# A change to a kernel

A Trainium2 kernel in raw Bass. Each change is traced through the code before it is run; then its result is given, and at the end why.

## The inputs

From the reference program:

~~~python
kernel_name = 'mk_prb_d1_jaxref_r4_a9d5df'
~~~

The reference program's inputs, by name, type and shape:

~~~text
L0_attn_x: float32 [8, 512, 256]
L0_attn_ln1_g: float32 [256]
L0_attn_ln1_b: float32 [256]
L0_attn_ln2_g: float32 [256]
L0_attn_ln2_b: float32 [256]
L0_attn_att_time_mix: float32 [1, 1, 256]
L0_attn_att_combined_mix: float32 [1, 1, 256]
L0_attn_time_decay: float32 [256]
L0_attn_time_first: float32 [256]
L0_attn_Wk: float32 [256, 256]
L0_attn_Wv: float32 [256, 256]
L0_attn_Wr: float32 [256, 256]
L0_attn_Wo: float32 [256, 256]
L0_attn_ffn_time_mix: float32 [1, 1, 256]
L0_attn_ffn_combined_mix: float32 [1, 1, 256]
L0_attn_Fk: float32 [1024, 256]
L0_attn_Fv: float32 [256, 1024]
L0_attn_Fr: float32 [256, 256]
L0_ffn_norm_weight: float32 [256]
L0_ffn_router_weight: float32 [16, 256]
L0_ffn_router_bias: float32 [16]
L0_ffn_fc1_weight: float32 [16, 1024, 256]
L0_ffn_fc1_bias: float32 [16, 1024]
L0_ffn_fc2_weight: float32 [16, 256, 1024]
L0_ffn_fc2_bias: float32 [16, 256]
~~~

## The kernel

This version passes the check below. Parts that the changes do not touch are left out, as marked.

~~~python
import numpy as np
import concourse.bass as bass
from concourse import mybir
from contextlib import ExitStack
F32, F32R, BF16, I32 = mybir.dt.float32, mybir.dt.float32r, mybir.dt.bfloat16, mybir.dt.int32
U32 = mybir.dt.uint32
ALU, ACT, AX = mybir.AluOpType, mybir.ActivationFunctionType, mybir.AxisListType
P = 128
NSEQ, T, C = 8, 512, 256
N = NSEQ * T
CC = C // P
TT = T // P
NT = N // P
H = 4 * C
HF = H // P
E, F, CAP = 16, 1024, N // 16
FF = F // P
HALVES = CAP // P
SEG = P // E
ROW = C + E
# ... lines 21 to 24 left out
DVE_PASS = 39
(LN1_G, LN1_B, LN2_G, LN2_B, TM1, CM1, TM2, CM2, DECAY, FIRST, NORM_W) = range(11)
# ... lines 27 to 32 left out
def build(nc, x, params, w_proj, w_fk, w_fv, router_w, router_b, fc1, fc1_b, fc2, fc2_b, const, bits_i, bits_f, out):
    rows = nc.dram_tensor("token_rows", (N, ROW), F32).ap()
# ... lines 35 to 37 left out
    with ctx:
        def sb(name, shape, dt=F32):
            return ctx.enter_context(nc.sbuf_tensor(name, shape, dt))
        def sem(name):
            return ctx.enter_context(nc.semaphore(name))
        prm = sb("prm", [P, 11, CC])
# ... lines 44 to 47 left out
        shift1 = sb("shift1", [P, CC])
        shift2 = sb("shift2", [P, CC])
# ... lines 50 to 61 left out
        idx = sb("idx", [P, 2 * E], U32)
        stat = sb("stat", [P, 10, NT])
        st = sb("st", [P, NT, 6])
        st2 = sb("st2", [P, TT, 6])
# ... lines 66 to 87 stand in the diff
            at[0] += n
            assert at[0] <= ARENA, at[0]
            return arena[:, at[0] - n:at[0]]
# ... lines 91 to 97 stand in the diff
        xres, obuf = (take(TT * C).rearrange("p (j c) -> p j c", j=TT) for _ in range(2))
        z2 = x4T.rearrange("p c t -> p (c t)").rearrange("p (j c) -> p j c", j=TT)
        at[0] = 0
        xall = take(NT * C)
# ... lines 102 to 108 stand in the diff
        lt, ex, pt, pm, mt = (take(NT * E) for _ in range(5))
        ph_i, pl_i = (take(NT * E).bitcast(I32) for _ in range(2))
        ph, pl = (take(NT * E // 2).bitcast(BF16) for _ in range(2))
# ... lines 112 to 118 stand in the diff
        idf = take(32).rearrange("p (g k) -> p g k", g=2)
        idr = take(P)[0:2 * E]
        at[0] = 0
        w1 = [zT[:, 0:2048].rearrange("p (c f) -> p c f", c=CC), zT[:, 4096:6144].rearrange("p (c f) -> p c f", c=CC)]
# ... lines 123 to 141 stand in the diff
        z_ready, zT_psum, zT_ready = sem("z_ready"), sem("zT_psum"), sem("zT_ready")
        lg_psum, lg_ready = sem("lg_psum"), sem("lg_ready")
        z_stored = [sem("z_stored0"), sem("z_stored1")]
        lg_stored = [sem("lg_stored0"), sem("lg_stored1")]
        xsel_in = sem("xsel_in")
        x1_ready, u1_ready, xm1_ready, u1_used = sem("x1_ready"), sem("u1_ready"), sem("xm1_ready"), sem("u1_used")
        k_done, r_done, v_done = sem("k_done"), sem("r_done"), sem("v_done")
        ek_ready, th_ready, v_used, th_used = sem("ek_ready"), sem("th_ready"), sem("v_used"), sem("th_used")
# ... lines 150 to 157 stand in the diff
        xres_in, out_stored = sem("xres_in"), sem("out_stored")
        cnt_ready, total_done = sem("cnt_ready"), sem("total_done")
        tok_psum, exp_ready, gates_ready, gates_stored = (sem(n) for n in (
            "tok_psum", "exp_ready", "gates_ready", "gates_stored"))
        sub_ready = sem("sub_ready")
        tail_cnt, tail_psum, onehots_ready, ids_psum = (sem(n) for n in (
            "tail_cnt", "tail_psum", "onehots_ready", "ids_psum"))
# ... lines 165 to 174 stand in the diff
            nc.tensor.matmul(o, wh, xl, start=False, stop=False)
            return nc.tensor.matmul(o, wl, xh, start=False, stop=stop)
        class Chain:
            def __init__(self, eng, s, per_round=()):
                self.eng, self.s, self.base, self.n = eng, s, 0, 0
                self.per_round = list(per_round)
            def step(self, ins):
                self.n += 1
                return ins.then_inc(self.s, 1)
            def join(self, behind=0):
                self.eng.wait_ge(self.s, self.base + (self.n - behind))
            def link(self, ins):
                self.step(ins)
                self.join()
                return ins
            def begin(self):
                self.start, self.base, self.n = self.base + self.n, 0, 0
                self.per, self.i = self.per_round.pop(0), 0
            def round(self, i):
                assert self.i == 0 or self.n == self.per, (self.n, self.per)
                self.base, self.n, self.i = self.start + i * self.per, 0, 1
            def end(self, rounds):
                assert self.n == self.per, (self.n, self.per)
                self.base, self.n = self.start + rounds * self.per, 0
        def after(eng, signal, value):
            if not (isinstance(value, int) and value <= 0):
                eng.wait_ge(signal, value)
        def tell(eng, ins, signal, value):
            ins.then_inc(signal, 1)
            eng.wait_ge(signal, value)
# ... lines 205 to 212 left out
        def pairs(eng, chain, n, body):
            chain.begin()
            for k in range(2):
                chain.round(k)
                body(k, k, True)
            with eng.Fori(1, n // 2) as j:
                for k in range(2):
# ... lines 220 to 225 stand in the diff
            x_t = x.rearrange("(g t p) c -> g p t c", g=4, p=P)
            sp.dma_start(cst[:, :], const).then_inc(const_in, 16)
            sp.dma_start(prm[:, :, :], params).then_inc(const_in, 16)
            for g in range(4):
                sp.dma_start(xall[:, g * 2048:(g + 1) * 2048].rearrange("p (t c) -> p t c", c=C), x_t[g]).then_inc(x_in[g], 16)
            sp.dma_start(rw[:, :, :], router_w).then_inc(router_in, 16)
            sp.dma_start(rb[:, :], router_b).then_inc(router_in, 16)
            sp.dma_start(bit_i[:, :], bits_i).then_inc(router_in, 16)
# ... lines 234 to 240 stand in the diff
                    sp.wait_ge(z_ready, 2 * j + k + 1)
                    sp.dma_start(z_rows[bass.ds(2 * j + k, 1), :, :, 0:C].rearrange("b p j r -> (b p) j r"), zst[k]).then_inc(z_stored[k], 16)
                    sp.wait_ge(lg_ready, 2 * j + k + 1)
                    sp.dma_start(logit_rows[bass.ds(2 * j + k, 1), :, :].rearrange("b e t -> (b e) t"), lgs[k]).then_inc(lg_stored[k], 16)
            for k in range(2):
                sp.wait_ge(lg_stored[k], 16 * NSEQ // 2)
                sp.wait_ge(z_stored[k], 16 * NSEQ // 2)
# ... lines 248 to 252 left out
            with sp.Fori(0, NSEQ - 1) as b:
                sp.wait_ge(out_ready, b + 1)
                sp.dma_start(out_b[bass.ds(b, 1), :, :, :].rearrange("b p j c -> (b p) j c"), obuf).then_inc(out_stored, 16)
                sp.wait_ge(out_stored, 16 * (b + 1))
                sp.dma_start(xres, x_b[bass.ds(b + 1, 1), :, :, :].rearrange("b p j c -> (b p) j c")).then_inc(xres_in, 16)
# ... lines 258 to 266 stand in the diff
            for q in range(TT):
                sp.dma_start(gate_rows[:, q, :, C:ROW],
                             gates[:, q * SEG * E:(q + 1) * SEG * E].rearrange("p (s e) -> p s e", e=E)).then_inc(gates_stored, 16)
            sp.wait_ge(ids_ready, 1)
            ids_v = index_rows.rearrange("(g e) (h l) -> (e h) g l", g=2, l=16)
            for g in range(2):
                sp.dma_start(ids_v[:, g, :], idf[:, g, :]).then_inc(ids_stored, 16)
# ... lines 274 to 331 stand in the diff
            ch.link(A.activation(decay[:, :], decay[:, :], ACT.Exp, scale=-1.0))
            A.activation(first[:, :], prm[:, FIRST, :], ACT.Exp).then_inc(mixing_ready, 1)
            act.wait_ge(router_in, 64)
            def stage_a(b, k, early):
                pair = (K_, V_)[k]
                act.wait_ge(zT_psum, b + 1)
                A.activation(zT_c[:, :, bass.ds(b * T, T)], pair[:, :, :], ACT.Copy).then_inc(zT_ready, 1)
# ... lines 339 to 341 left out
                A.activation(lgs[k], R_[0:E, k, :], ACT.Identity, bias=rb[:, 0:1]).then_inc(lg_ready, 1)
            pairs(act, ch, NSEQ, stage_a)
            def mix_in(b, k):
                for c in range(CC):
                    ch.step(A.activation(x1p[k][:, c, 1:T + 1], zT_c[:, c, bass.ds(b * T, T)], ACT.Identity,
# ... lines 347 to 353 stand in the diff
                A.activation(ek, ek, ACT.Exp).then_inc(ek_ready, 1)
                act.wait_ge(r_done, b + 1)
                after(act, y_ready, b)
                A.activation(th, R_[:, :, :], ACT.Tanh, scale=0.5).then_inc(th_ready, 1)
            def ffn(b):
                act.wait_ge(fr_done, b + 1)
                A.activation(thf, R_[:, :, :], ACT.Tanh, scale=0.5).then_inc(thf_ready, 1)
# ... lines 361 to 372 stand in the diff
                for j in range(TT):
                    last = A.activation(z2[:, j, :], K_[:, j // 2, (j % 2) * C:(j % 2 + 1) * C], ACT.Identity,
                                        scale=sm[:, 5, j:j + 1], bias=sm[:, 6, j:j + 1])
                last.then_inc(z2_ready, 1)
                act.wait_ge(z2T_done, b + 1)
                after(act, x4_ready, b)
                for c in range(CC):
                    last = A.activation(x3p[:, c, 1:T + 1], V_[:, c, :], ACT.Identity,
                                        scale=prm[:, LN2_G, c:c + 1], bias=prm[:, LN2_B, c:c + 1])
                last.then_inc(x3_ready, 1)
# ... lines 383 to 389 stand in the diff
            attention(0)
            mix_in(1, 1)
            norm2(0)
            def one(b, k):
                attention(b)
                last_one = isinstance(b, int)
                if not last_one:
                    act.wait_ge(x2_ready, b)
                    act.wait_ge(xm1_ready, b + 1)
                    mix_in(b + 1, 1 - k)
                ffn(b - 1)
                norm2(b)
            passes(act, ch, one)
# ... lines 403 to 427 stand in the diff
            M = nc.tensor
            pe.wait_ge(const_in, 32)
            def stage_a(b, k, early):
                pair = (K_, V_)[k]
                pe.wait_ge(z_ready, b + 1)
                if not early:
                    pe.wait_ge(zT_ready, b - 1)
                for j in range(TT):
                    for c in range(CC):
                        last = M.transpose(pair[:, c, j * P:(j + 1) * P], zst[k][:, j, c * P:(c + 1) * P], ident)
                last.then_inc(zT_psum, 1)
# ... lines 439 to 443 left out
                for c in range(CC):
                    last = M.matmul(R_[0:E, k, :], rwn[:, c, :], zT_c[:, c, bass.ds(b * T, T)], start=(c == 0), stop=(c == CC - 1))
                last.then_inc(lg_psum, 1)
# ... lines 447 to 451 left out
            def project(w, out_pair, sig):
                for m in range(CC):
                    for c in range(CC):
                        o = slice(m * P, (m + 1) * P)
                        last = product3(out_pair[:, m, :], wproj_h[:, w, c, o], wproj_l[:, w, c, o],
                                        *(v[:, c, :] for v in ((y_h, y_l) if w == 3 else (xm2_h, xm2_l) if w == 4 else (xm1_h, xm1_l))),
                                        start=(c == 0), stop=(c == CC - 1))
                last.then_inc(sig, 1)
            def kvr(b):
                pe.wait_ge(xm1_ready, b + 1)
                after(pe, z2_ready, b)
                project(0, K_, k_done)
                project(2, R_, r_done)
# ... lines 465 to 474 stand in the diff
                    pe.wait_ge(th_ready, b + 2)
                project(4, R_, fr_done)
                for f in range(HF):
                    if f >= 2:
                        pe.wait_ge(relu_done, b * HF + f - 1)
                    elif search and f == 0:
                        pe.wait_ge(ek_ready, b + 2)
                    for c in range(CC):
                        o = slice(f * P, (f + 1) * P)
                        last = product3(K_[:, f % 2, :], wfk_h[:, c, o], wfk_l[:, c, o], xm2_h[:, c, :], xm2_l[:, c, :],
                                        start=(c == 0), stop=(c == CC - 1))
                    last.then_inc(fk_done, 1)
                    if search and f % 2 == 0:
                        step_total(b, f // 2)
                    if f >= 2:
                        hidden_out(b, f - 2)
# ... lines 491 to 497 stand in the diff
                    total().then_inc(total_done, 1)
            def attention_out(b):
                pe.wait_ge(y_ready, b + 1)
                project(3, V_, wo_done)
            def to_tokens(pair, src, sig):
                for j in range(TT):
                    for c in range(CC):
                        last = M.transpose(pair[:, j // 2, (j % 2) * C + c * P:(j % 2) * C + (c + 1) * P],
                                           src[:, c, j * P:(j + 1) * P], ident)
                last.then_inc(sig, 1)
            def x4_tokens(b):
                pe.wait_ge(x4_ready, b + 1)
                pe.wait_ge(thf_ready, b + 1)
                to_tokens(R_, x4T, x4tok)
            def norm2(b):
# ... lines 513 to 516 left out
                for c in range(CC):
                    for j in range(TT):
                        last = M.transpose(V_[:, c, j * P:(j + 1) * P], z2[:, j, c * P:(c + 1) * P], ident)
                last.then_inc(z2T_done, 1)
# ... lines 521 to 533 left out
            for q in range(TT):
                last = M.transpose(K_[:, 0, q * P:(q + 1) * P], xsel[:, q * P:(q + 1) * P], ident)
            last.then_inc(tok_psum, 1)
            pe.wait_ge(tail_cnt, 1)
            M.matmul(V_[:, 0, 0:2], cst[:, BLOCK:BLOCK + P], cnt[:, 0:2], start=True, stop=True)
            M.matmul(V_[:, 0, 4:6], cst[:, TRI:TRI + P], cnt[:, 0:2], start=True, stop=True).then_inc(tail_psum, 1)
            pe.wait_ge(tail_cnt, 2)
            M.matmul(V_[:, 0, 0:1], cst[:, TRI:TRI + P], cnt[:, 0:1], start=True, stop=True).then_inc(tail_psum, 1)
            pe.wait_ge(tail_cnt, 3)
            for q in range(TT):
                last = M.transpose(V_[:, 1, q * P:(q + 1) * P], pos[:, q * P:(q + 1) * P], ident)
            last.then_inc(tail_psum, 1)
            pe.wait_ge(onehots_ready, 1)
            for n in range(NT):
                for g in range(2):
                    lo, hi = (n * E + g * 8) * 16, (n * E + g * 8 + 8) * 16
                    last = M.matmul(O_[:, g, 0:256], onehot[:, lo:hi], place[:, 2 * lo:2 * hi], start=(n == 0), stop=(n == NT - 1))
# ... lines 551 to 592 stand in the diff
                dve.wait_ge(x_in[g], 16)
                for t in range(8 * g, 8 * g + 8):
                    ins = V.bn_stats(st[:, t, :], xall[:, t * C:(t + 1) * C])
            ch.link(ins)
            def moments(s, mean, dif, m2, var, tmp):
                ch.step(V.tensor_tensor(mean, s[:, :, 1], s[:, :, 4], ALU.add))
# ... lines 599 to 604 left out
            V.tensor_scalar(stat[:, 3, :], stat[:, 7, :], EPS, None, ALU.add).then_inc(var_ready, 1)
# ... lines 606 to 608 left out
            V.tensor_scalar(stat[:, 5, :], stat[:, 8, :], EPS, None, ALU.add).then_inc(var2_ready, 1)
# ... lines 610 to 614 left out
            for c in range(CC):
                ins = V.tensor_scalar(rwn[:, c, :], rw[:, c, :], prm[:, NORM_W, c:c + 1], None, ALU.mult)
            ins.then_inc(rwn_ready, 1)
# ... lines 618 to 620 left out
            def stage_a(b, k, early):
# ... lines 622 to 624 left out
                for j in range(TT):
                    t = b * TT + j
                    ins = V.tensor_scalar(zst[k][:, j, :], xall[:, bass.ds(t * C, C)], stat[:, 8, bass.ds(t, 1)],
                                          stat[:, 9, bass.ds(t, 1)], ALU.mult, ALU.add)
                ins.then_inc(z_ready, 1)
            pairs(dve, ch, NSEQ, stage_a)
            dve.wait_ge(proj_in, 16)
            ch.link(V.tensor_scalar(raw_proj[:, 3, :, :], raw_proj[:, 3, :, :], 0.5, None, ALU.mult))
            ch.link(V.tensor_copy(wproj_h[:, :, :, :], raw_proj))
            ch.step(V.tensor_tensor(wproj_l[:, :, :, :], raw_proj, wproj_h[:, :, :, :].bitcast(F32), ALU.subtract))
            dve.wait_ge(fk_in, 16)
# ... lines 636 to 642 stand in the diff
                dve.wait_ge(lg_stored[k], 8 * NSEQ)
            for v in (*x1p, x3p):
# ... lines 645 to 647 left out
            tell(dve, V.memset(bp[:, :, 0:1], 0.0), arena_b, 1)
            dve.wait_ge(xsel_in, 16)
            V.tensor_scalar(junk[:, :], xsel[:, :], 0.0, None, ALU.is_ge, ALU.add, accum_out=cnt[:, 0:1]).then_inc(cnt_ready, 1)
# ... lines 651 to 665 left out
            def mix(b, src, u, shift, cm, hi, lo, ready):
                ch.step(V.scalar_tensor_tensor(xm[:, 0, :], src[:, 0, 0:T], shift[:, 0:1], u[:, 0, :], ALU.mult, ALU.add))
                ch.link(V.scalar_tensor_tensor(xm[:, 1, :], src[:, 1, 0:T], shift[:, 1:2], u[:, 1, :], ALU.mult, ALU.add))
                ch.link(V.scalar_tensor_tensor(xm[:, 1, :], src[:, 1, 2:T + 2], prm[:, cm, 1:2], xm[:, 1, :], ALU.mult, ALU.add))
                ch.link(V.tensor_copy(hi[:, :, :], xm))
                tell(dve, V.tensor_tensor(lo[:, :, :], xm, hi[:, :, :].bitcast(F32), ALU.subtract), ready, b + 1)
            def wkv(b, search):
                dve.wait_ge(k_done, b + 1)
                V.tensor_scalar(ek, K_[:, :, :], K_CLAMP, None, ALU.min).then_inc(clamp_ready, 1)
# ... lines 675 to 704 left out
                after(dve, wo_done, b)
                ch.link(V.tensor_copy(y_h[:, :, :], kv))
                if search:
                    decide(b, 4)
# ... lines 709 to 717 stand in the diff
            def ffn_out(b):
                dve.wait_ge(x4tok, b + 1)
                dve.wait_ge(xres_in, 16 * b + 16)
                tell(dve, V.tensor_tensor(obuf.rearrange("p (a j) c -> p a (j c)", a=2), R_[:, :, :],
                                        xres.rearrange("p (a j) c -> p a (j c)", a=2), ALU.add), out_ready, b + 1)
# ... lines 723 to 725 left out
            def norm2(b):
                dve.wait_ge(x2tok, b + 1)
                after(dve, z2_ready, b)
                for j in range(TT):
                    ins = V.bn_stats(st2[:, j, :], K_[:, j // 2, (j % 2) * C:(j % 2 + 1) * C])
                ch.link(ins)
                moments(st2, sm[:, 0, :], sm[:, 1, :], sm[:, 2, :], sm[:, 3, :], sm[:, 7, :])
                V.tensor_scalar(sm[:, 4, :], sm[:, 3, :], EPS, None, ALU.add).then_inc(v2_ready, 1)
                dve.wait_ge(r2_ready, b + 1)
# ... lines 735 to 741 stand in the diff
            mix1(1, 1)
            residual1(0, 0)
# ... lines 744 to 761 left out
            dve.wait_ge(out_stored, 16 * NSEQ)
# ... lines 763 to 809 left out
            tell(dve, V.tensor_scalar(place_v[:, :, 0, :], place_v[:, :, 0, :], cst[:, PCOL:PCOL + 1], None, ALU.mult), onehots_ready, 1)
            dve.wait_ge(ids_psum, 1)
            for g in range(2):
                ch.link(V.tensor_tensor(diag, O_[:, g, 0:256].rearrange("p (e k) -> p e k", e=8),
                                        cst[:, DIAG:DIAG + 8].unsqueeze(2).to_broadcast([P, 8, 32]), ALU.mult))
                ch.link(V.tensor_reduce(ids[:, g, :], diag.rearrange("p e k -> p k e"), AX.X, ALU.add))
# ... lines 816 to 832 stand in the diff
    A = {k: np.asarray(v) for k, v in inputs.items()}
    a = {k[len("L0_attn_"):]: v for k, v in A.items() if k.startswith("L0_attn_")}
    m = {k[len("L0_ffn_"):]: v for k, v in A.items() if k.startswith("L0_ffn_")}
# ... lines 836 to 879 left out
~~~

## The check

Each version is built for the chip and then run in the instruction-level simulator with its race detector on. The run must end, and the outputs must be finite and agree with the reference within bounds. A version can fail by a data race, a semaphore race, a deadlock, NaN or inf, wrong values, a read of memory that it has not written, or a refusal by the build. The simulator fills memory that was never written with NaN and refuses most reads of bytes that still belong to an earlier tile.

## Change 1, to the kernel above

~~~diff
--- before.py
+++ after.py
@@ -66,22 +66,27 @@
         sm = sb("sm", [P, 8, TT])
         negh = sb("negh", [P, NT])
         junk = sb("junk", [P, T], BF16)
-        hr = [sb(f"hr{i}", [P, T]) for i in range(2)]
-        wproj_h = sb("wproj_h", [P, 5, CC, C], F32R)
-        wproj_l = sb("wproj_l", [P, 5, CC, C], F32R)
-        wfk_h = sb("wfk_h", [P, CC, H], F32R)
-        wfk_l = sb("wfk_l", [P, CC, H], F32R)
-        xm1_h = sb("xm1_h", [P, CC, T], F32R)
-        xm1_l = sb("xm1_l", [P, CC, T], F32R)
-        xm2_h = sb("xm2_h", [P, CC, T], F32R)
-        xm2_l = sb("xm2_l", [P, CC, T], F32R)
-        y_h = sb("y_h", [P, CC, T], F32R)
-        y_l = sb("y_l", [P, CC, T], F32R)
-        wfv = sb("wfv", [P, HF, C])
+        hr, h32 = ([sb(f"{n}{i}", [P, T]) for i in range(2)] for n in ("hr", "h"))
+        ROUNDED = 22528
+        rounded = sb("rounded", [P, ROUNDED], F32R)
+        taken = [0]
+        def round_take(n):
+            taken[0] += n
+            assert taken[0] <= ROUNDED, taken[0]
+            return rounded[:, taken[0] - n:taken[0]]
+        wproj_h, wproj_l = (round_take(5 * CC * C).rearrange("p (w c o) -> p w c o", w=5, c=CC) for _ in range(2))
+        wfk_h, wfk_l = (round_take(CC * H).rearrange("p (c o) -> p c o", c=CC) for _ in range(2))
+        wfv_h, wfv_l = (round_take(HF * C).rearrange("p (f o) -> p f o", f=HF) for _ in range(2))
+        xm1_h, xm1_l, xm2_h, xm2_l, y_h, y_l = (round_take(CC * T).rearrange("p (c t) -> p c t", c=CC) for _ in range(6))
+        h_h, h_l = ([round_take(T) for _ in range(3)] for _ in range(2))
+        taken[0] = 0
+        w1_h, w1_l = ([round_take(CC * F).rearrange("p (c f) -> p c f", c=CC) for _ in range(2)] for _ in range(2))
+        w2_h, w2_l = ([round_take(FF * C).rearrange("p (f d) -> p f d", f=FF) for _ in range(2)] for _ in range(2))
+        xe_h, xe_l = ([round_take(CC * CAP).rearrange("p (c n) -> p c n", c=CC) for _ in range(2)] for _ in range(2))
+        he_h, he_l = ([round_take(2 * CAP).rearrange("p (i n) -> p i n", i=2) for _ in range(FF // 2)] for _ in range(2))
         zT = sb("zT", [P, CC * N])
         zT_c = zT[:, :].rearrange("p (c n) -> p c n", c=CC)
-        hid = sb("hid", [P, HF, T])
-        ARENA = 19340
+        ARENA = 17200
         arena = sb("arena", [P, ARENA])
         at = [0]
         def take(n):
@@ -91,7 +96,8 @@
         x1p = [take(CC * (T + 2)).rearrange("p (c t) -> p c t", c=CC) for _ in range(2)]
         def chunks():
             return take(CC * T).rearrange("p (c t) -> p c t", c=CC)
-        u1, u2, xm, ek, th, kv, num, den, x2T, thf, x4T = (chunks() for _ in range(11))
+        u, xm, ek, th, kv, num, den, thf, x4T = (chunks() for _ in range(9))
+        x2T = kv
         ap = take(CC * (T + 1)).rearrange("p (c t) -> p c t", c=CC)
         bp = take(CC * (T + 1)).rearrange("p (c t) -> p c t", c=CC)
         x3p = take(CC * (T + 2)).rearrange("p (c t) -> p c t", c=CC)
@@ -102,7 +108,8 @@
         zst = [take(TT * C).rearrange("p (j c) -> p j c", j=TT) for _ in range(2)]
         raw_proj = take(5 * CC * C).rearrange("p (w c o) -> p w c o", w=5, c=CC)
         raw_fk = take(CC * H).rearrange("p (c o) -> p c o", c=CC)
-        lgs = [take(T)[0:E] for _ in range(2)]
+        raw_fv = take(HF * C).rearrange("p (f o) -> p f o", f=HF)
+        lgs = [hr[k][0:E, :] for k in range(2)]
         at[0] = 0
         gt, eq, eqpre, mask, pre, pos = (take(T) for _ in range(6))
         ones = take(T)
@@ -112,7 +119,7 @@
         smx = take(4 * NT).rearrange("p (k n) -> p k n", k=4)
         iota_b = take(8).bitcast(BF16)
         tile_b = take(NT // 2).bitcast(BF16)
-        onehot = hid[:, :, :].rearrange("p f t -> p (f t)").bitcast(BF16)
+        onehot = zT[:, 4096:8192].bitcast(BF16)
         place = take(NT * E * 16).bitcast(BF16)
         diag = take(2 * P).rearrange("p (e k) -> p e k", e=8)
         ids = take(2 * 32).rearrange("p (g k) -> p g k", g=2)
@@ -123,19 +130,21 @@
         w2 = [zT[:, 2048:4096].rearrange("p (f d) -> p f d", f=FF), zT[:, 6144:8192].rearrange("p (f d) -> p f d", f=FF)]
         xe = [take(HALVES * ROW).rearrange("p (h r) -> p h r", h=HALVES) for _ in range(2)]
         xeT = [take(CC * CAP).rearrange("p (c n) -> p c n", c=CC) for _ in range(2)]
-        he = [take(FF * CAP).rearrange("p (f n) -> p f n", f=FF) for _ in range(2)]
-        ye = [take(HALVES * C).rearrange("p (h d) -> p h d", h=HALVES) for _ in range(2)]
+        he = [take(2 * CAP).rearrange("p (i n) -> p i n", i=2) for _ in range(2)]
+        ye = take(HALVES * C).rearrange("p (h d) -> p h d", h=HALVES)
         yg = [take(HALVES * C).rearrange("p (h d) -> p h d", h=HALVES) for _ in range(2)]
         b2 = [take(C) for _ in range(2)]
         b1f = take(E * FF)
         b1 = b1f.rearrange("p (e f) -> p e f", e=E)
-        idx2 = sb("idx2", [P, 2, 2], U32)
+        gate = take(2 * HALVES).rearrange("p (k h) -> p k h", k=2)
+        idx_g = sb("idx_g", [P, 2, HALVES], U32)
+        idx_s = sb("idx_s", [P, 2, HALVES], U32)
         ps = [ctx.enter_context(nc.psum_tensor(f"pair{i}", [P, 2, T], F32)) for i in range(4)]
         K_, V_, R_, O_ = ps
         const_in, proj_in, fk_in, fv_in, router_in, b1_in = (sem(n) for n in (
             "const_in", "proj_in", "fk_in", "fv_in", "router_in", "b1_in"))
         x_in = [sem(f"x_in{g}") for g in range(4)]
-        dve_done, act_done, pool_done = sem("dve_done"), sem("act_done"), sem("pool_done")
+        dve_done, act_done = sem("dve_done"), sem("act_done")
         zero_done, var_ready, rstd_ready, var2_ready, rstd2_ready = (sem(n) for n in (
             "zero_done", "var_ready", "rstd_ready", "var2_ready", "rstd2_ready"))
         arena_b, mixing_ready = sem("arena_b"), sem("mixing_ready")
@@ -150,8 +159,9 @@
         y_ready, wo_done, x2_ready, x2tok = sem("y_ready"), sem("wo_done"), sem("x2_ready"), sem("x2tok")
         v2_ready, r2_ready, ln2_ready = sem("v2_ready"), sem("r2_ready"), sem("ln2_ready")
         z2_ready, z2T_done, u2_ready, xm2_ready = sem("z2_ready"), sem("z2T_done"), sem("u2_ready"), sem("xm2_ready")
-        fr_done, thf_ready, fk_done, relu_done, h_ready, fv_done = (sem(n) for n in (
-            "fr_done", "thf_ready", "fk_done", "relu_done", "h_ready", "fv_done"))
+        fr_done, thf_ready, fk_done, relu_done, hh_ready = (sem(n) for n in (
+            "fr_done", "thf_ready", "fk_done", "relu_done", "hh_ready"))
+        hl_ready, h_used = sem("hl_ready"), sem("h_used")
         clamp_ready = sem("clamp_ready")
         x3_ready, rwn_ready = sem("x3_ready"), sem("rwn_ready")
         x4_ready, x4tok, out_ready = sem("x4_ready"), sem("x4tok"), sem("out_ready")
@@ -165,10 +175,13 @@
         ids_ready, ids_stored, idr_in, idT_psum, idx_ready = (sem(n) for n in (
             "ids_ready", "ids_stored", "idr_in", "idT_psum", "idx_ready"))
         w1_in, w2_in, b2_in = ([sem(f"{n}_in{i}") for i in range(2)] for n in ("w1", "w2", "b2"))
-        idx2_early, idx2_ready = sem("idx2_early"), sem("idx2_ready")
+        idx_g_early, idx_g_ready, idx_s_early, idx_s_ready = (sem(n) for n in (
+            "idx_g_early", "idx_g_ready", "idx_s_early", "idx_s_ready"))
         rows_in = [sem("rows_in0"), sem("rows_in1")]
-        xeT_psum, xeT_ready, fc1_done, he_ready, fc2_done, ye_ready, yg_ready = (sem(n) for n in (
-            "xeT_psum", "xeT_ready", "fc1_done", "he_ready", "fc2_done", "ye_ready", "yg_ready"))
+        w1h_ready, w1l_ready, w2h_ready, w2l_ready = (sem(n) for n in ("w1h_ready", "w1l_ready", "w2h_ready", "w2l_ready"))
+        xeT_psum, xeT_ready, xeh_ready, xel_ready = (sem(n) for n in ("xeT_psum", "xeT_ready", "xeh_ready", "xel_ready"))
+        fc1_done, gelu_done, heh_ready, hel_ready, fc2_done, ye_ready, yg_ready = (sem(n) for n in (
+            "fc1_done", "gelu_done", "heh_ready", "hel_ready", "fc2_done", "ye_ready", "yg_ready"))
         added = sem("added")
         def product3(o, wh, wl, xh, xl, start, stop):
             nc.tensor.matmul(o, wh, xh, start=start, stop=False)
@@ -220,6 +233,16 @@
                     chain.round(2 * j + k)
                     body(2 * j + k, k, False)
             chain.end(n)
+        def first_of(i):
+            return isinstance(i, int) and i == 0
+        def last_of(i, n):
+            return isinstance(i, int) and i == n - 1
+        def experts(eng, body):
+            body(0, 0)
+            with eng.Fori(0, (E - 2) // 2) as j:
+                for k in range(2):
+                    body(1 + 2 * j + k, (1 + k) % 2)
+            body(E - 1, (E - 1) % 2)
         block = ctx.enter_context(nc.Block())
         @block.sync
         def _(sp):
@@ -234,7 +257,7 @@
             sp.dma_start(bit_f[:, :], bits_f).then_inc(router_in, 16)
             sp.dma_start(raw_proj, w_proj).then_inc(proj_in, 16)
             sp.dma_start(raw_fk, w_fk).then_inc(fk_in, 16)
-            sp.dma_start(wfv[:, :, :], w_fv).then_inc(fv_in, 16)
+            sp.dma_start(raw_fv, w_fv).then_inc(fv_in, 16)
             z_rows = rows.rearrange("(b j p) r -> b p j r", b=NSEQ, p=P)
             with sp.Fori(0, NSEQ // 2) as j:
                 for k in range(2):
@@ -258,9 +281,8 @@
             sp.wait_ge(out_ready, NSEQ)
             sp.dma_start(out_b[NSEQ - 1], obuf).then_inc(out_stored, 16)
             sp.wait_ge(u1_ready, NSEQ)
-            for k in range(2):
-                sp.dma_start(w1[k], fc1[k]).then_inc(w1_in[k], 16)
-                sp.dma_start(w2[k], fc2[k]).then_inc(w2_in[k], 16)
+            sp.dma_start(w1[0], fc1[0]).then_inc(w1_in[0], 16)
+            sp.dma_start(w2[0], fc2[0]).then_inc(w2_in[0], 16)
             sp.wait_ge(out_stored, 16 * NSEQ)
             sp.wait_ge(gates_ready, 1)
             gate_rows = rows.rearrange("(s q p) r -> p q s r", s=SEG, p=P)
@@ -274,58 +296,78 @@
             sp.wait_ge(ids_stored, 32)
             sp.dma_start(idr, index_rows.rearrange("e (h n) -> (e h) n", n=P)).then_inc(idr_in, 16)
             sp.wait_ge(idx_ready, 1)
+            sp.dma_start(w1[1], fc1[1]).then_inc(w1_in[1], 16)
             sp.dma_start(b1, fc1_b).then_inc(b1_in, 16)
+            sp.dma_start(w2[1], fc2[1]).then_inc(w2_in[1], 16)
             for k in range(2):
                 sp.dma_start(b2[k], fc2_b[k:k + 1, :].to_broadcast([P, C])).then_inc(b2_in[k], 16)
             with sp.Fori(1, E // 2) as j:
                 for k in range(2):
                     e = 2 * j + k
-                    sp.wait_ge(fc2_done, e - 1)
+                    sp.wait_ge(w1l_ready, e - 1)
                     sp.dma_start(w1[k], fc1[bass.ds(e, 1), :, :, :].rearrange("e p c f -> (e p) c f")).then_inc(w1_in[k], 16)
+                    sp.wait_ge(w2l_ready, e - 1)
                     sp.dma_start(w2[k], fc2[bass.ds(e, 1), :, :, :].rearrange("e p f d -> (e p) f d")).then_inc(w2_in[k], 16)
                     sp.wait_ge(ye_ready, e - 1)
                     sp.dma_start(b2[k], fc2_b[bass.ds(e, 1), :].to_broadcast([P, C])).then_inc(b2_in[k], 16)
         @block.gpsimd
         def _(pool):
-            ch = Chain(pool, pool_done, [0])
             G = nc.gpsimd
             pool.wait_ge(zero_done, 1)
             pool.wait_ge(var_ready, 1)
             G.tensor_tensor(stat[:, 4, :], stat[:, 3, :], negh[:, :], ALU.pow).then_inc(rstd_ready, 1)
             pool.wait_ge(var2_ready, 1)
             G.tensor_tensor(stat[:, 6, :], stat[:, 5, :], negh[:, :], ALU.pow).then_inc(rstd2_ready, 1)
-            with pool.Fori(0, NSEQ) as b:
+            def rstd2(b):
                 pool.wait_ge(v2_ready, b + 1)
                 G.tensor_tensor(sm[:, 5, :], sm[:, 4, :], negh[:, 0:TT], ALU.pow).then_inc(r2_ready, 1)
-            for q in range(1):
-                pool.wait_ge(gates_stored, 16 * TT)
+            def hidden_low(b):
+                for f in range(HF):
+                    pool.wait_ge(hh_ready, b * HF + f + 1)
+                    G.tensor_tensor(h_l[f % 3], h32[f % 2][:, :], h_h[f % 3].bitcast(F32), ALU.subtract).then_inc(hl_ready, 1)
+            rstd2(0)
+            with pool.Fori(1, NSEQ) as b:
+                hidden_low(b - 1)
+                rstd2(b)
+            hidden_low(NSEQ - 1)
+            pool.wait_ge(gates_stored, 16 * TT)
+            pool.wait_ge(idx_ready, 1)
+            pool.wait_ge(out_stored, 16 * NSEQ)
+            def gather(e, k):
+                early = isinstance(e, int) and e < 2
+                after(pool, xel_ready, 0 if early else e - 1)
+                G.tensor_copy(idx_g[:, k, :], idx[:, bass.ds(2 * e, 2)]).then_inc(idx_g_early if early else idx_g_ready, 1)
                 pool.wait_ge(idx_ready, 1)
-                pool.wait_ge(out_stored, 16 * NSEQ)
+                pool.wait_ge(*((idx_g_early, e + 1) if early else (idx_g_ready, e - 1)))
+                for h in range(HALVES):
+                    G.indirect_dma_start(out=xe[k][:, h, :], out_offset=None, in_=rows,
+                                         in_offset=bass.IndirectOffsetOnAxis(ap=idx_g[:, k, h:h + 1], axis=0)).then_inc(rows_in[k], 16)
             def scatter(e, k):
-                pool.wait_ge(idx_ready, 1)
                 pool.wait_ge(yg_ready, e + 1)
                 after(pool, added, 2 * 16 * e)
+                G.tensor_copy(idx_s[:, k, :], idx[:, bass.ds(2 * e, 2)]).then_inc(idx_s_ready, 1)
+                pool.wait_ge(idx_ready, 1)
+                pool.wait_ge(idx_s_ready, e + 1)
                 for h in range(HALVES):
-                    G.indirect_dma_start(out=out, out_offset=bass.IndirectOffsetOnAxis(ap=idx2[:, k, h:h + 1], axis=0),
+                    G.indirect_dma_start(out=out, out_offset=bass.IndirectOffsetOnAxis(ap=idx_s[:, k, h:h + 1], axis=0),
                                          in_=yg[k][:, h, :], in_offset=None, compute_op=ALU.add).then_inc(added, 16)
-            def slot(e, k, early):
-                if not early:
-                    pool.wait_ge(yg_ready, e - 1)
-                    pool.wait_ge(added, 2 * 16 * (e - 1))
-                G.tensor_copy(idx2[:, k, :], idx[:, bass.ds(2 * e, 2)]).then_inc(idx2_early if early else idx2_ready, 1)
-                pool.wait_ge(idx_ready, 1)
-                pool.wait_ge(*((idx2_early, e + 1) if early else (idx2_ready, e - 1)))
-                for h in range(HALVES):
-                    G.indirect_dma_start(out=xe[k][:, h, :], out_offset=None, in_=rows,
-                                         in_offset=bass.IndirectOffsetOnAxis(ap=idx2[:, k, h:h + 1], axis=0)).then_inc(rows_in[k], 16)
-                if not (early and k == 0):
+            def w1_low(e, k):
+                pool.wait_ge(w1h_ready, e + 1)
+                G.tensor_tensor(w1_l[k], w1[k], w1_h[k].bitcast(F32), ALU.subtract).then_inc(w1l_ready, 1)
+            def slot(e, k):
+                if not last_of(e, E):
+                    gather(e + 1, 1 - k)
+                    w1_low(e + 1, 1 - k)
+                if not first_of(e):
                     scatter(e - 1, 1 - k)
-            pairs(pool, ch, E, slot)
+            gather(0, 0)
+            w1_low(0, 0)
+            experts(pool, slot)
             scatter(E - 1, 1)
             pool.wait_ge(added, 2 * 16 * E)
         @block.scalar
         def _(act):
-            ch = Chain(act, act_done, [0, 2, 0])
+            ch = Chain(act, act_done, [0, 2])
             A = nc.scalar
             act.wait_ge(const_in, 32)
             ch.link(A.activation(decay[:, :], prm[:, DECAY, :], ACT.Exp))
@@ -347,7 +389,7 @@
                                          scale=prm[:, LN1_G, c:c + 1], bias=prm[:, LN1_B, c:c + 1]))
                 ch.join()
                 for c in range(CC):
-                    last = A.activation(u1[:, c, :], x1p[k][:, c, 1:T + 1], ACT.Copy, scale=prm[:, TM1, c:c + 1])
+                    last = A.activation(u[:, c, :], x1p[k][:, c, 1:T + 1], ACT.Copy, scale=prm[:, TM1, c:c + 1])
                 last.then_inc(u1_ready, 1)
             def attention(b):
                 act.wait_ge(clamp_ready, b + 1)
@@ -361,12 +403,18 @@
                 for f in range(HF + 1):
                     if f < HF:
                         if f >= 2:
-                            act.wait_ge(h_ready, b * HF + f - 1)
+                            act.wait_ge(hh_ready, b * HF + f - 1)
                         act.wait_ge(fk_done, b * HF + f + 1)
                         A.activation(hr[f % 2][:, :], K_[:, f % 2, :], ACT.Relu).then_inc(relu_done, 1)
                     if f > 0:
                         act.wait_ge(relu_done, b * HF + f)
-                        A.activation(hid[:, f - 1, :], hr[(f - 1) % 2][:, :], ACT.Square).then_inc(h_ready, 1)
+                        g = f - 1
+                        if g >= 2:
+                            act.wait_ge(hl_ready, b * HF + g - 1)
+                        if g >= 3:
+                            act.wait_ge(h_used, b * HF + g - 2)
+                        A.activation(h32[g % 2][:, :], hr[g % 2][:, :], ACT.Square)
+                        A.activation(h_h[g % 3], hr[g % 2][:, :], ACT.Square).then_inc(hh_ready, 1)
             def norm2(b):
                 act.wait_ge(ln2_ready, b + 1)
                 after(act, z2T_done, b)
@@ -383,7 +431,7 @@
                 act.wait_ge(x3_ready, b + 1)
                 after(act, xm2_ready, b)
                 for c in range(CC):
-                    last = A.activation(u2[:, c, :], x3p[:, c, 1:T + 1], ACT.Copy, scale=prm[:, TM2, c:c + 1])
+                    last = A.activation(u[:, c, :], x3p[:, c, 1:T + 1], ACT.Copy, scale=prm[:, TM2, c:c + 1])
                 last.then_inc(u2_ready, 1)
             act.wait_ge(arena_b, 1)
             mix_in(0, 0)
@@ -403,25 +451,47 @@
             ffn(NSEQ - 1)
             act.wait_ge(sub_ready, 1)
             A.activation(ex, lt, ACT.Exp).then_inc(exp_ready, 1)
-            act.wait_ge(b1_in, 16)
-            def slot(e, k, early):
+            def w_high(e, k, w, w_h, w_in, used, ready):
+                act.wait_ge(w_in[k], 8 * (e - k) + 16)
+                after(act, used, 4 * (e - 1))
+                A.activation(w_h[k], w[k], ACT.Copy).then_inc(ready, 1)
+            def w1_high(e, k):
+                w_high(e, k, w1, w1_h, w1_in, fc1_done, w1h_ready)
+            def w2_high(e, k):
+                w_high(e, k, w2, w2_h, w2_in, fc2_done, w2h_ready)
+            def rows_to_channels(e, k):
                 act.wait_ge(xeT_psum, e + 1)
-                if not early:
-                    act.wait_ge(fc1_done, 4 * (e - 1))
+                after(act, xel_ready, e - 1)
                 for c in range(CC):
                     last = A.activation(xeT[k][:, c, :], K_[:, k, c * CAP:(c + 1) * CAP], ACT.Copy,
                                         scale=prm[:, NORM_W, c:c + 1])
                 last.then_inc(xeT_ready, 1)
-                if not early:
-                    act.wait_ge(fc2_done, e - 1)
-                for fp in range(FF // 2):
-                    act.wait_ge(fc1_done, 4 * e + fp + 1)
-                    bank = (V_, R_)[fp // 2]
-                    for i in range(2):
-                        last = A.activation(he[k][:, 2 * fp + i, :], bank[:, fp % 2, i * CAP:(i + 1) * CAP], ACT.Gelu,
-                                            bias=b1f[:, bass.ds(e * FF + 2 * fp + i, 1)])
-                    last.then_inc(he_ready, 1)
-            pairs(act, ch, E, slot)
+            def gelu(e, fp):
+                act.wait_ge(fc1_done, 4 * e + fp + 1)
+                if not (first_of(e) and fp < 2):
+                    act.wait_ge(hel_ready, 4 * e + fp - 1)
+                for i in range(2):
+                    last = A.activation(he[fp % 2][:, i, :], V_[:, fp % 2, i * CAP:(i + 1) * CAP], ACT.Gelu,
+                                        bias=b1f[:, bass.ds(e * FF + 2 * fp + i, 1)])
+                last.then_inc(gelu_done, 1)
+            def slot(e, k):
+                more = not last_of(e, E)
+                gelu(e, 0)
+                if more:
+                    w1_high(e + 1, 1 - k)
+                gelu(e, 1)
+                if more:
+                    rows_to_channels(e + 1, 1 - k)
+                gelu(e, 2)
+                if more:
+                    w2_high(e + 1, 1 - k)
+                gelu(e, 3)
+            act.wait_ge(idx_ready, 1)
+            w1_high(0, 0)
+            w2_high(0, 0)
+            rows_to_channels(0, 0)
+            act.wait_ge(b1_in, 16)
+            experts(act, slot)
         @block.tensor
         def _(pe):
             ch = Chain(pe, act_done, [0, 0, 0])
@@ -465,10 +535,12 @@
                 after(pe, u2_ready, b)
                 project(1, V_, v_done)
             def hidden_out(b, f):
-                pe.wait_ge(h_ready, b * HF + f + 1)
+                pe.wait_ge(hl_ready, b * HF + f + 1)
                 for m in range(CC):
-                    last = M.matmul(O_[:, m, :], wfv[:, f, m * P:(m + 1) * P], hid[:, f, :], start=(f == 0), stop=(f == HF - 1))
-                return last
+                    o = slice(m * P, (m + 1) * P)
+                    last = product3(O_[:, m, :], wfv_h[:, f, o], wfv_l[:, f, o], h_h[f % 3], h_l[f % 3],
+                                    start=(f == 0), stop=(f == HF - 1))
+                last.then_inc(h_used, 1)
             def ffn(b, search):
                 pe.wait_ge(xm2_ready, b + 1)
                 if search:
@@ -491,7 +563,7 @@
                 if search:
                     step_total(b, 4)
                 hidden_out(b, HF - 2)
-                hidden_out(b, HF - 1).then_inc(fv_done, 1)
+                hidden_out(b, HF - 1)
             def step_total(b, i):
                 if i < STEPS:
                     pe.wait_ge(cnt_ready, b * STEPS + i + 2)
@@ -551,42 +623,58 @@
             last.then_inc(ids_psum, 1)
             pe.wait_ge(idr_in, 16)
             M.transpose(K_[:, 1, 0:2 * E], idr, cst[0:2 * E, IDENT:IDENT + 2 * E]).then_inc(idT_psum, 1)
-            pe.wait_ge(idx_ready, 1)
-            def back(e, k):
-                pe.wait_ge(he_ready, 4 * (e + 1))
-                pe.wait_ge(w2_in[k], 8 * (e - k) + 16)
-                for h in range(HALVES):
-                    for f in range(FF):
-                        last = M.matmul(O_[:, k, h * C:(h + 1) * C], he[k][:, f, h * P:(h + 1) * P], w2[k][:, f, :],
-                                        start=(f == 0), stop=(f == FF - 1))
-                last.then_inc(fc2_done, 1)
-            def slot(e, k, early):
+            def rows_to_channels(e, k):
                 pe.wait_ge(rows_in[k], 16 * (e - k) + 32)
-                if not early:
-                    pe.wait_ge(xeT_ready, e - 1)
+                after(pe, xeT_ready, e - 1)
                 for c in range(CC):
                     for h in range(HALVES):
                         last = M.transpose(K_[:, k, c * CAP + h * P:c * CAP + (h + 1) * P], xe[k][:, h, c * P:(c + 1) * P], ident)
                 last.then_inc(xeT_psum, 1)
-                pe.wait_ge(xeT_ready, e + 1)
-                pe.wait_ge(w1_in[k], 8 * (e - k) + 16)
-                for fp in range(FF // 2):
-                    bank = (V_, R_)[fp // 2]
-                    if not (early and k == 0):
-                        pe.wait_ge(he_ready, 4 * (e - 1) + fp + 1)
-                    for i in range(2):
-                        f = 2 * fp + i
-                        for c in range(CC):
-                            last = M.matmul(bank[:, fp % 2, i * CAP:(i + 1) * CAP], w1[k][:, c, f * P:(f + 1) * P], xeT[k][:, c, :],
-                                            start=(c == 0), stop=(c == CC - 1))
-                    last.then_inc(fc1_done, 1)
-                if not (early and k == 0):
-                    back(e - 1, 1 - k)
-            pairs(pe, ch, E, slot)
-            back(E - 1, 1)
+            def fc1_pair(e, k, fp):
+                if fp == 0:
+                    pe.wait_ge(w1l_ready, e + 1)
+                    pe.wait_ge(xel_ready, e + 1)
+                if not (first_of(e) and fp < 2):
+                    pe.wait_ge(gelu_done, 4 * e + fp - 1)
+                for i in range(2):
+                    f = slice((2 * fp + i) * P, (2 * fp + i + 1) * P)
+                    for c in range(CC):
+                        last = product3(V_[:, fp % 2, i * CAP:(i + 1) * CAP], w1_h[k][:, c, f], w1_l[k][:, c, f],
+                                        xe_h[k][:, c, :], xe_l[k][:, c, :], start=(c == 0), stop=(c == CC - 1))
+                last.then_inc(fc1_done, 1)
+            def fc2_pair(e, k, fp):
+                if fp == 0:
+                    pe.wait_ge(w2l_ready, e + 1)
+                    after(pe, ye_ready, e - 1)
+                pe.wait_ge(hel_ready, 4 * e + fp + 1)
+                for i in range(2):
+                    for h in range(HALVES):
+                        t = slice(h * P, (h + 1) * P)
+                        last = product3((R_, O_)[k][:, h, 0:C], he_h[fp][:, i, t], he_l[fp][:, i, t],
+                                        w2_h[k][:, 2 * fp + i, :], w2_l[k][:, 2 * fp + i, :],
+                                        start=(fp == 0 and i == 0), stop=(fp == 3 and i == 1))
+                last.then_inc(fc2_done, 1)
+            def slot(e, k):
+                fc1_pair(e, k, 0)
+                if not first_of(e):
+                    fc2_pair(e - 1, 1 - k, 2)
+                fc1_pair(e, k, 1)
+                if not first_of(e):
+                    fc2_pair(e - 1, 1 - k, 3)
+                if not last_of(e, E):
+                    rows_to_channels(e + 1, 1 - k)
+                fc1_pair(e, k, 2)
+                fc2_pair(e, k, 0)
+                fc1_pair(e, k, 3)
+                fc2_pair(e, k, 1)
+            pe.wait_ge(idx_ready, 1)
+            rows_to_channels(0, 0)
+            experts(pe, slot)
+            fc2_pair(E - 1, 1, 2)
+            fc2_pair(E - 1, 1, 3)
         @block.vector
         def _(dve):
-            ch = Chain(dve, dve_done, [0, DVE_PASS, 0])
+            ch = Chain(dve, dve_done, [0, DVE_PASS])
             V = nc.vector
             V.memset(negh[:, :], -0.5).then_inc(zero_done, 1)
             for g in range(4):
@@ -636,7 +724,9 @@
             ch.link(V.tensor_copy(wfk_h[:, :, :], raw_fk))
             ch.step(V.tensor_tensor(wfk_l[:, :, :], raw_fk, wfk_h[:, :, :].bitcast(F32), ALU.subtract))
             dve.wait_ge(fv_in, 16)
-            ch.link(V.tensor_scalar(wfv[:, :, :], wfv[:, :, :], 0.5, None, ALU.mult))
+            ch.link(V.tensor_scalar(raw_fv, raw_fv, 0.5, None, ALU.mult))
+            ch.link(V.tensor_copy(wfv_h[:, :, :], raw_fv))
+            ch.step(V.tensor_tensor(wfv_l[:, :, :], raw_fv, wfv_h[:, :, :].bitcast(F32), ALU.subtract))
             dve.wait_ge(zT_psum, NSEQ)
             for k in range(2):
                 dve.wait_ge(z_stored[k], 8 * NSEQ)
@@ -709,9 +799,9 @@
                 tell(dve, V.tensor_tensor(y_l[:, :, :], kv, y_h[:, :, :].bitcast(F32), ALU.subtract), y_ready, b + 1)
             def mix1(b, k):
                 dve.wait_ge(u1_ready, b + 1)
-                mix(b, x1p[k], u1, shift1, CM1, xm1_h, xm1_l, xm1_ready)
+                mix(b, x1p[k], u, shift1, CM1, xm1_h, xm1_l, xm1_ready)
             def ffn_end(b):
-                dve.wait_ge(fv_done, b + 1)
+                dve.wait_ge(h_used, HF * (b + 1))
                 dve.wait_ge(thf_ready, b + 1)
                 ch.link(V.scalar_tensor_tensor(x4T, thf, 1.0, O_[:, :, :], ALU.add, ALU.mult))
                 tell(dve, V.tensor_tensor(x4T, x4T, x3p[:, :, 1:T + 1], ALU.add), x4_ready, b + 1)
@@ -735,7 +825,7 @@
                 tell(dve, V.scalar_tensor_tensor(sm[:, 6, :], sm[:, 0, :], -1.0, sm[:, 5, :], ALU.mult, ALU.mult), ln2_ready, b + 1)
             def mix2(b):
                 dve.wait_ge(u2_ready, b + 1)
-                mix(b, x3p, u2, shift2, CM2, xm2_h, xm2_l, xm2_ready)
+                mix(b, x3p, u, shift2, CM2, xm2_h, xm2_l, xm2_ready)
             dve.wait_ge(mixing_ready, 1)
             mix1(0, 0)
             wkv(0, False)
@@ -816,17 +906,46 @@
             tell(dve, V.scalar_tensor_tensor(idf, ids[:, :, 16:32], float(P), ids[:, :, 0:16], ALU.mult, ALU.add), ids_ready, 1)
             dve.wait_ge(idT_psum, 1)
             V.tensor_copy(idx[:, :], K_[:, 1, 0:2 * E]).then_inc(idx_ready, 1)
-            def slot(e, k, early):
-                dve.wait_ge(fc2_done, e + 1)
+            def split_rows(e, k):
+                dve.wait_ge(xeT_ready, e + 1)
+                V.tensor_copy(gate[:, k, :], xe[k][:, :, bass.ds(e + C, 1)].rearrange("p h o -> p (h o)"))
+                after(dve, fc1_done, 4 * (e - 1))
+                tell(dve, V.tensor_copy(xe_h[k], xeT[k]), xeh_ready, e + 1)
+                V.tensor_tensor(xe_l[k], xeT[k], xe_h[k].bitcast(F32), ALU.subtract).then_inc(xel_ready, 1)
+            def split_hidden(e, fp):
+                dve.wait_ge(gelu_done, 4 * e + fp + 1)
+                if not first_of(e):
+                    dve.wait_ge(fc2_done, 4 * e + fp - 3)
+                tell(dve, V.tensor_copy(he_h[fp], he[fp % 2]), heh_ready, 4 * e + fp + 1)
+                V.tensor_tensor(he_l[fp], he[fp % 2], he_h[fp].bitcast(F32), ALU.subtract).then_inc(hel_ready, 1)
+            def w2_low(e, k):
+                dve.wait_ge(w2h_ready, e + 1)
+                V.tensor_tensor(w2_l[k], w2[k], w2_h[k].bitcast(F32), ALU.subtract).then_inc(w2l_ready, 1)
+            def result(e, k):
+                dve.wait_ge(fc2_done, 4 * e + 4)
                 dve.wait_ge(b2_in[k], 8 * (e - k) + 16)
-                if not early:
-                    dve.wait_ge(added, 2 * 16 * (e - 1))
-                tell(dve, V.tensor_tensor(ye[k], O_[:, k, :].rearrange("p (h d) -> p h d", h=HALVES),
-                                        b2[k].unsqueeze(1).to_broadcast([P, HALVES, C]), ALU.add), ye_ready, e + 1)
+                after(dve, idx_s_ready, e)
+                tell(dve, V.tensor_tensor(ye, (R_, O_)[k][:, :, 0:C], b2[k].unsqueeze(1).to_broadcast([P, HALVES, C]), ALU.add),
+                     ye_ready, e + 1)
                 for h in range(HALVES):
-                    ins = V.tensor_scalar(yg[k][:, h, :], ye[k][:, h, :], xe[k][:, h, bass.ds(e + C, 1)], None, ALU.mult)
-                ins.then_inc(yg_ready, 1)
-            pairs(dve, ch, E, slot)
+                    ins = V.tensor_scalar(yg[k][:, h, :], ye[:, h, :], gate[:, k, h:h + 1], None, ALU.mult)
+                tell(dve, ins, yg_ready, e + 1)
+            def slot(e, k):
+                more = not last_of(e, E)
+                split_hidden(e, 0)
+                split_hidden(e, 1)
+                if not first_of(e):
+                    result(e - 1, 1 - k)
+                if more:
+                    split_rows(e + 1, 1 - k)
+                split_hidden(e, 2)
+                if more:
+                    w2_low(e + 1, 1 - k)
+                split_hidden(e, 3)
+            split_rows(0, 0)
+            w2_low(0, 0)
+            experts(dve, slot)
+            result(E - 1, 1)
 def kernel(**inputs):
     import concourse.bacc as bacc
     from concourse.bass_utils import run_bass_kernel_spmd
~~~

### Trace

1. The hunks in order.
- `hr`, `h32`: four [P,512] tiles. One F32R tensor `rounded` holds two overlaid layouts; `hid` goes; ARENA is 17200.
- `u1`/`u2` become `u`; `x2T = kv`.
- `raw_fv` enters the arena; `lgs` moves onto `hr`; `onehot` moves onto `zT[:, 4096:8192]`.
- Expert buffers: `he` with 2 slots, one `ye`, new `gate`, `idx_g`, `idx_s`.
- Semaphores: `hh_ready`, `hl_ready`, `h_used`, and the `w1h/w1l/w2h/w2l/xeh/xel/heh/hel` set.
- `experts` helper, SP reload waits, Pool `hidden_low`/`gather`/`scatter`/`w1_low`, ACT, PE and DVE expert slots.

2. Sizes. `rounded`, first layout: 5120+4096+4096+6144+3072 = 22528, exactly the bound. Second layout: w1 8192, w2 8192, xe 2048, he 4096 = 22528.
Arena A: 2056 + 9·1024 + 2052 + 1028 + 2048 = 16400. Startup: 8192+2048+2560+2048+2048 = 16896. Tail: 3584+2560+1024+512+152+8192+256+64+32+128 = 16504. All are below 17200.
SBUF words: before, 17408+1024+4096+19340 = 41868; after, 22528+2048+17200 = 41776 (plus 4 for the index tiles). The total falls.

3. Has `xres` moved onto live data? It was at 16400:17424, clear of the old startup layout. It is now at 14352:15376, over `raw_fk` (12800:14848) and `raw_fv` (14848:16896), which DVE reads before `arena_b`. Later loads follow `out_ready`, hence after DVE. The first load and its waits are in lines 248 to 252, left out, so this place stays undecided.
`obuf` is written by DVE itself, after its raw reads.

4. `lgs` on `hr`: DVE waits `lg_stored[k], 8*NSEQ` = 64 before signalling `arena_b`, and ACT waits `arena_b` before any FFN Relu. Ordered.

5. Shared `u`. Could ACT `mix_in(2)` overwrite `u` before DVE `mix2(0)` has read it? ACT `attention(1)` waits `clamp_ready` 2, the start of `wkv(1)`. The searching `wkv(1)` needs totals from PE `ffn(0)`, which begins with `wait_ge(xm2_ready, 1)`; DVE is in order, so `mix2(0)` must precede `wkv(1)`.
In the other direction, ACT `norm2(0)` waits `ln2_ready` 1. The printed DVE order puts `mix1(1,1)` and `residual1(0,0)` ahead of norm2. The loop's own order is left out, but the prologue shows its shape.
`x2T = kv`: DVE norm2 waits `x2tok` b+1, when PE has finished reading x2T, before the next `wkv`.

6. Hidden ring. ACT g=2 waits `hl_ready` b·8+1, so Pool has finished g=0 of `h32[0]`. g=3 waits `h_used` b·8+1, so the matmuls of g=0 are done.
For b=1, g=0 there is no direct wait on `h32[0]` or `h_h[0]`. ACT has waited `fr_done` 2, and PE issues that project after `hidden_out(0,7)`, which waited `hl_ready` 8. The Trainium skill's page on TensorE states that matmuls start and complete in program order, so the old readers are done.
`h_l[f%3]` follows from `hh_ready`, which ACT raises after its `h_used` wait.
Deadlock? PE at f needs `hl_ready` f−1; ACT square f−1 needs `hidden_out(f−4)`, issued at PE f−2. The lags do not meet. Pool's `rstd2(b)` behind `hidden_low(b-1)` is safe: DVE norm2(b) waits x2tok, which PE gives after `ffn(b-1)`.

7. Chain counts: Pool's chain is gone; DVE and ACT drop the third entry with their second `pairs` call. The new links for wfv lie before `begin()` and fold into its start.

8. Handover to experts. `idx_ready` comes from DVE after `idT_psum`, so PE is past all `rounded` reads; ACT waits it before `w1_high(0,0)`. SP loads only `w1[0]`, `w2[0]` (zT 0:4096) after `u1_ready` 8; the halves under `onehot` load after `idx_ready`. Pool waits gates, idx and out stores.

9. Expert indices: e=0 k=0; e=1..14 dynamic with k=e%2; e=15 k=1. `8*(e-k)+16` gives 16, 16, 32, 32, ... and 128 at the end, matching eight loads per slot. `rows_in`: 32 at e=0, 64 at e=2.
idx_g: two early increments; at e=2 the wait is `idx_g_ready` 1. The overwrite is behind `xel_ready` 1, thus behind the old gather and its gate copy.

10. PE against ACT and DVE. `fc1_pair(e,0)` waits `gelu_done` 4e−1 = gelu(e−1,2), the same V_ bank; fp=2 waits 4e+1. `gelu` waits `hel_ready` 4e+fp−1, the split two pairs back. `split_hidden` waits `fc2_done` 4e+fp−3 = pair fp of e−1.
`w_high` waits 4(e−1): expert e−2 is done. SP reload e waits `w1l_ready` and `w2l_ready` e−1 and `ye_ready` e−1, each the old e−2 reader. `xeT[k]` waits `xel_ready` e−1.
fc2 writes R_ or O_ after `ye_ready` e−1, so result(e−2) has read that pair.

11. Is `yg[k]` free when `result(e)` writes it? There is no direct `added` wait. `idx_s_ready` ≥ e means Pool passed `added` ≥ 32(e−1) before copying for e−1; scatter e−2 has landed. The Trainium skill's DMA page says a full count means the data landed, and here each wait takes the full total. `ye` and `gate` are both written and read by DVE alone, with `tell` waits between.

12. Deadlock in a middle slot, e=5. PE: fc1(5,0), fc2(4,2), fc1(5,1), fc2(4,3), rows(6), fc1(5,2), fc2(5,0). ACT: gelu 0, w1_high(6), gelu 1, rows(6), gelu 2, w2_high(6). DVE: splits 0 and 1, result(4), split_rows(6), split 2, w2_low(6), split 3. Pool: gather(6) on `xel_ready` 5, w1_low(6), scatter(4) on `yg_ready` 5. result(4) needs idx_s_ready 4 from scatter(3), slot 4. SP w1(6) sits behind b2(5) → `ye_ready` 4, result(3), slot 4. No cycle. Last slot: `fc2_pair(15,1,2/3)`, result(15) and scatter(15) close the counts.

13. PSUM groups: the fc2 groups for h=0,1 are in separate banks, so an interleaved start cannot clear the other's bits. The fc1 groups i=0,1 share a bank but run one after the other. FFN groups m use separate banks.

14. Legality: Pool touches only SBUF tiles (`w1`, `h32`, `idx`), none in PSUM. The F32R operands are written as F32R by ACT, DVE or Pool. The gate view `rearrange("p h o -> p (h o)")` merges a stride of 272 with a size-1 dim; the printed `(b p)` merge after a one-wide `bass.ds` is similar but has the unit dim outside. A small doubt remains.

15. Weighing: no printed line shows a fault. The riskiest new access is the DVE overwrite of `yg[k]`, closed by `after(dve, idx_s_ready, e)`. Remaining doubts are the first `xres` load, whose waits are not visible, and the gate view. The forecast is a pass.

Verdict before the run: it passes the check (chance of passing: 75 in 100).

### Result

The version passed the check.

## Why change 1 passed

A near version failed with a data race:

~~~text
RaceCondition: Single-core race (core 0)
WRITE(arena) without proper synchronization with prior op READ(arena) which is DVE instruction #581, but this WRITE is only synchronized with DVE instructions through #580. The current op is SDMA packets on SWDGE queue 0 (qPoolDynamic) engines 0,1,2,3,4,5,6,7,8,9,10,11,12,13,14,15 (#0 on engine 0).
Prior Instruction I-3740 : DVE TensorCopy out=[dt.float32@arena_set+5312:[[17200, 128], [1, 2]]] in=[dt.float32@arena_set+256:[[17200, 128], [272, 2]]] 
[cut]
~~~

From that version to this one:

~~~diff
--- before.py
+++ after.py
@@ -908,6 +908,6 @@
             V.tensor_copy(idx[:, :], K_[:, 1, 0:2 * E]).then_inc(idx_ready, 1)
             def split_rows(e, k):
+                dve.wait_ge(xeT_ready, e + 1)
                 V.tensor_copy(gate[:, k, :], xe[k][:, :, bass.ds(e + C, 1)].rearrange("p h o -> p (h o)"))
-                dve.wait_ge(xeT_ready, e + 1)
                 after(dve, fc1_done, 4 * (e - 1))
                 tell(dve, V.tensor_copy(xe_h[k], xeT[k]), xeh_ready, e + 1)
~~~

The easiest break is the new read of `xe[k]` that copies the gate column into `gate`. In `split_rows`, `dve.wait_ge(xeT_ready, e + 1)` now stands before it. ACT raises `xeT_ready` after `xeT_psum`. PE raises that after its transposes of `xe[k]`, which follow `pe.wait_ge(rows_in[k], 16 * (e - k) + 32)`. At e=0 this is 32, both gathers' full increments. The Trainium skill's DMA page says the full count means the data has landed.

The near version copies the gate first and waits afterwards. Its message fits e=0, k=0: the input starts at arena word 256, which is column C+0 of `xe[0]`, with row step 272. The output at 5312 is where `gate` begins: 1088+1024+1024+512+1024+512+128 = 5312. The SWDGE write is likely `gather(0, 0)`. Pool waits `idx_ready`, raised by the DVE copy into `idx` directly before the gate copy, which fits "only synchronized with DVE instructions through #580". Neither the gather nor the read waited for the other.

The rule comes from the code and the message: a read of gathered rows needs a wait that descends from their arrival. For reuse, `after(pool, xel_ready, 0 if early else e - 1)` holds the next gather behind the gate copy.

On a chip. No chip run of this version is shown, and a pass in the simulator leaves that open.

The trace in hindsight. The forecast was right. The trace only partly reached the decisive place: step 9 checked that a later gather cannot overwrite the gate column too soon ("behind the old gather and its gate copy"). No step checked that the gate copy follows the arrival of its own rows through `xeT_ready`. Step 15 gave the `yg[k]` overwrite as the riskiest access; the line it cites does close that one.

Step 3 left the first `xres` load open and step 5 leaned on a left-out loop order; the pass settles both for the simulator only. It also settles step 14's doubt whether the gate view builds. The trace named no second fault.

To carry over. When a change copies a column out of a gathered buffer so that the buffer can be reused early, check both sides: that the copy stands after a wait descending from the gather's full count, and that the next gather waits for the copy.
